# A change to a kernel

A Trainium2 kernel in raw Bass. Each change is traced through the code before it is run; then its result is given, and at the end why.

## The inputs

The reference program's inputs, by name, type and shape:

~~~text
L0_attn_a_x: float32 [16, 256, 128]
L0_attn_a_Wq: float32 [128, 128]
L0_attn_a_bq: float32 [128]
L0_attn_a_Wk: float32 [128, 128]
L0_attn_a_bk: float32 [128]
L0_attn_a_Wv: float32 [128, 128]
L0_attn_a_bv: float32 [128]
L0_attn_a_Wo: float32 [128, 128]
L0_attn_a_bo: float32 [128]
L0_attn_a_rw: float32 [16, 8, 64]
L0_attn_b_Wq: float32 [128, 128]
L0_attn_b_bq: float32 [128]
L0_attn_b_Wk: float32 [128, 128]
L0_attn_b_bk: float32 [128]
L0_attn_b_Wv: float32 [128, 128]
L0_attn_b_bv: float32 [128]
L0_attn_b_Wo: float32 [128, 128]
L0_attn_b_bo: float32 [128]
L0_ffn_wqkv: float32 [2, 128, 1536]
L0_ffn_q_scale: float32 [2, 64]
L0_ffn_k_scale: float32 [2, 64]
L0_ffn_wo: float32 [2, 512, 128]
L0_ffn_ln_g: float32 [2, 128]
L0_ffn_ln_b: float32 [2, 128]
L0_ffn_w1: float32 [2, 128, 682]
L0_ffn_b1: float32 [2, 682]
L0_ffn_w2: float32 [2, 341, 128]
L0_ffn_b2: float32 [2, 128]
~~~

## The kernel

This version passes the check below. Parts that the changes do not touch are left out, as marked.

~~~python
from contextlib import ExitStack, contextmanager
import numpy as np
import concourse.bass as bass
from concourse import mybir
F32 = mybir.dt.float32
F32R = mybir.dt.float32r
BF16 = mybir.dt.bfloat16
ACT = mybir.ActivationFunctionType
ALU = mybir.AluOpType
AX = mybir.AxisListType
P = 128
SEQS, SEQ, DIM = 16, 256, 128
TOK = SEQS * SEQ
PAIR = 2 * SEQ
PAIRS = TOK // PAIR
DEPTH = 2
HEADS, DH, WINDOW = 8, 64, 64
INNER = HEADS * DH
CHUNKS = INNER // P
HID = int(DIM * 4 * 2 / 3)
# ... lines 21 to 27 left out
    half = np.arange(0, DH, 2, dtype=np.float64)
# ... lines 29 to 56 left out
def load_block(nc, K):
    with nc.Block() as block:
        @block.sync
        def _(sp):
            sp.dma_start(K.ident[:], K.d["c_ident"]).then_inc(K.s.const_in, 16)
            sp.dma_start(K.tok[:], K.d["L0_attn_a_x"].rearrange("b (u p) c -> p (b u) c", p=P)).then_inc(K.s.x_in, 16)
            sp.dma_start(K.rot[:], K.d["c_rot"]).then_inc(K.s.const_in, 16)
            sp.dma_start(K.rsum[:, 0, 0, 0:2 * P], K.d["c_mask"]).then_inc(K.s.const_in, 16)
            sp.dma_start(K.mean_w[:], K.d["c_mean"]).then_inc(K.s.const_in, 16)
            sp.dma_start(K.cent_w[:], K.d["c_cent"]).then_inc(K.s.const_in, 16)
            sp.wait_ge(K.s.const_in, 16 * 5)
        @block.gpsimd
        def _(pool):
            for semaphore in K.s.primed:
                pool.sem_inc(semaphore, 1)
            pool.memset(K.eps[:], EPS_LN)
            pool.memset(K.ssb[:], SS_BIAS)
            pool.memset(K.rsb[:], float(20.0 * np.log(2.0)))
        @block.tensor
        def _(pe):
            pe.wait_ge(K.s.const_in, 16 * 5)
            pe.wait_ge(K.s.x_in, 16)
            for j in range(PAIRS):
                if j >= 2:
                    pe.wait_ge(K.s.xt_out, j - 1)
                for q in range(4):
                    mm = pe.transpose(K.proj[j % 2][:, q * P:(q + 1) * P], K.tok[:, 4 * j + q, :], K.ident[:])
                mm.then_inc(K.s.xt_done, 1)
        @block.vector
        def _(dve):
            dve.wait_ge(K.s.const_in, 16 * 5)
            dve.tensor_copy(K.mask[:], K.rsum[:, 0, 0, 0:2 * P])
            dve.tensor_copy(K.identb[:], K.ident[:])
            for j in range(PAIRS):
                dve.wait_ge(K.s.xt_done, j + 1)
                dve.tensor_copy(K.X[:, j * PAIR:(j + 1) * PAIR], K.proj[j % 2][:]).then_inc(K.s.xt_out, 1)
def store_block(nc, K):
    with nc.Block() as block:
        @block.vector
        def _(dve):
            for j in range(PAIRS):
                sl = slice(j * PAIR, (j + 1) * PAIR)
                dve.tensor_tensor(K.X[:, sl], K.X[:, sl], K.Y[:, sl], ALU.add).then_inc(K.s.fin_sum, 1)
            for j in range(PAIRS):
                dve.wait_ge(K.s.fin_t, j + 1)
                dve.tensor_copy(K.tok[:, 4 * j:4 * j + 4, :], K.proj[j % 2][:].rearrange("p (q c) -> p q c", c=P)).then_inc(K.s.fin_out, 1)
        @block.tensor
        def _(pe):
            for j in range(PAIRS):
                pe.wait_ge(K.s.fin_sum, j + 1)
                if j >= 2:
                    pe.wait_ge(K.s.fin_out, j - 1)
                for q in range(4):
                    t0 = j * PAIR + q * P
                    mm = pe.transpose(K.proj[j % 2][:, q * P:(q + 1) * P], K.X[:, t0:t0 + P], K.ident[:])
                mm.then_inc(K.s.fin_t, 1)
        @block.sync
        def _(sp):
            out = K.out.rearrange("b (u p) c -> p (b u) c", p=P)
            for j in range(PAIRS):
                sp.wait_ge(K.s.fin_out, j + 1)
                sp.dma_start(out[:, 4 * j:4 * j + 4, :], K.tok[:, 4 * j:4 * j + 4, :]).then_inc(K.s.stored, 16)
            sp.wait_ge(K.s.stored, 16 * PAIRS)
def norm_block(nc, K, n, add_y=False, shift=False, affine=False, split=False):
    S = K.s
# ... lines 122 to 126 left out
            def _(pool):
                pool.memset(K.lns[:], 0.0)
    with nc.Block() as block:
# ... lines 130 to 151 left out
        def _(pe):
            with pe.Fori(0, HALF_RUN) as i:
                g = n * HALF_RUN + i
                for b in range(2):
                    pe.wait_ge(S.ln_src, 2 * g + b + 1)
                    pe.wait_ge(S.ln_cent, 1 + 2 * g + b)
                    pe.matmul(K.proj[b][:], K.mean_w[:], K.lns[:, b], start=True, stop=True).then_inc(S.ln_mean, 1)
                for b in range(2):
                    pe.wait_ge(S.ln_sq, 2 * g + b + 1)
                    pe.matmul(K.sc[b][:], K.mean_w[:], K.lnq[:, b], start=True, stop=True).then_inc(S.ln_var, 1)
# ... lines 162 to 175 left out
        def _(dve):
            with dve.Fori(0, HALF_RUN) as i:
# ... lines 178 to 185 left out
                for b in range(2):
                    t0 = (i * 2 + b) * PAIR
                    sl = bass.ds(t0, PAIR)
# ... lines 189 to 194 left out
                for b in range(2):
                    if split:
                        t0 = (i * 2 + b) * PAIR
                        sl = bass.ds(t0, PAIR)
# ... lines 199 to 207 left out
    S = K.s
# ... lines 209 to 251 left out
def attention_block(nc, K, n):
    S = K.s
    pt = K.pt
# ... lines 255 to 258 left out
    slot = lambda t: 3 * (t // 2) + 2 * (t % 2)
    with nc.Block() as block:
# ... lines 261 to 283 left out
        def _(pe):
# ... lines 285 to 303 left out
            def scores(i):
# ... lines 305 to 314 left out
                for s in range(2):
                    for w in (1, 0, 3, 2):
                        first = s * SEQ + max(0, w - 1) * WINDOW
                        keys = slice(first, s * SEQ + (w + 1) * WINDOW)
                        rows = slice(s * SEQ + w * WINDOW, s * SEQ + (w + 1) * WINDOW)
                        at = s * SEQ + w // 2 * P
                        for e in range(2):
                            r = slice(e * DH, (e + 1) * DH)
                            mm = pe.matmul(K.sc[e][w % 2 * 64:w % 2 * 64 + 64, at:at + keys.stop - keys.start],
# ... lines 324 to 326 left out
            def turn_probabilities(i):
                for e in range(2):
                    pe.wait_ge(S.f_pn, 2 * TILES * n + 2 * i + e + 1)
                    pe.wait_ge((S.f_tq, S.f_tk)[e], TILES * n + min(i + LEAD, TILES))
                    for k in range(4):
                        mm = pe.transpose(pt[e][:, tokens(k)], K.prob[:, i % 2, e, k], K.ident[:])
                    mm.then_inc(S.f_pt, 1)
            def attend(i):
# ... lines 335 to 343 left out
                for s in range(2):
                    for k, (q0, q1) in enumerate(((0, P), (P, P + 64), (P + 64, SEQ))):
                        for e in range(2):
# ... lines 347 to 349 left out
                            mm = pe.matmul(K.ob[e * DH:(e + 1) * DH, s * SEQ + q0:s * SEQ + q1],
                                           K.v[:, b, 3 * s + k, hc], K.ptb[:, r, e, blk, q], start=True, stop=True)
                mm.then_inc(S.f_pv, 1)
            def turn_tile(i, j, w):
# ... lines 354 to 358 left out
                for c in range(CHUNKS):
                    mm = pe.transpose(pt[w][:, tokens(c)], K.sm[:, j % 2, w, tokens(c)], K.ident[:])
                mm.then_inc((S.f_ttq, S.f_ttk)[w], 1)
            def project(i):
                p, c = divmod(i, 4)
                pe.wait_ge(S.f_ot, TILES * n + i + 1)
                if c == 0 and p >= 1:
                    pe.wait_ge(S.f_y, PAIRS * n + p)
                pe.matmul(K.ss[:], K.wo[:, c], K.ot[:, c], start=(c == 0), stop=(c == CHUNKS - 1)).then_inc(S.f_wo, 1)
# ... lines 368 to 385 left out
        def _(dve):
# ... lines 387 to 408 left out
            def maxima(i):
                for e in range(2):
                    dve.wait_ge(S.f_sc, 2 * TILES * n + 2 * i + e + 1)
                    dve.tensor_reduce(K.nmax[:, e], blocks(K.sc[e][:]), AX.X, ALU.max, negate=True).then_inc(S.f_mx, 1)
# ... lines 413 to 417 left out
            def inverses(i):
                dve.wait_ge(S.f_ex, 2 * TILES * n + 2 * i + 2)
                dve.reciprocal(K.rden[:, i % 2], K.den[:, i % 2]).then_inc(S.f_rd, 1)
# ... lines 421 to 426 left out
            def residual(p):
                sl = slice(p * PAIR, (p + 1) * PAIR)
                dve.wait_ge(S.f_wo, TILES * n + 4 * (p + 1))
                dve.tensor_tensor(K.Y[:, sl], K.ss[:], K.Y[:, sl], ALU.add).then_inc(S.f_y, 1)
# ... lines 431 to 457 left out
        def _(act):
# ... lines 459 to 465 left out
            def exponentials(i):
                r = i % 2
                for e in range(2):
# ... lines 469 to 471 left out
                    for k in range(4):
                        ins = act.activation(K.prob[:, r, e, k], K.sc[e][:, tokens(k)], ACT.Exp,
                                             bias=K.nmax[:, e, k:k + 1], accum_out=K.den[:, r, e, k:k + 1])
# ... lines 475 to 491 left out
            def inverse_norms(j):
                act.wait_ge(S.f_cl, TILES * n + j + 1)
                act.activation(K.lss[:], K.ssc[:], ACT.Ln, scale=SS_SCALE, bias=K.ssb[:]).then_inc(S.f_ln, 1)
# ... lines 495 to 497 left out
                act.activation(K.rnt[:, j % 2], K.lss[:], ACT.Exp, scale=-0.5, bias=K.rsb[:]).then_inc(S.f_rn, 1)
            def keep_queries(j):
# ... lines 500 to 503 left out
                act.copy(K.qT[:, q % 2, :, tokens(t)], blocks(pt[0][:])).then_inc(S.f_tq, 1)
# ... lines 505 to 521 left out
        def _(pool):
            def normalise(i):
                r = i % 2
                for e in range(2):
                    pool.wait_ge(S.f_rd, TILES * n + i + 1)
                    pool.tensor_tensor(K.prob[:, r, e], K.prob[:, r, e], K.rden[:, r, e].unsqueeze(2).broadcast_to([P, 4, P]),
                                       ALU.mult).then_inc(S.f_pn, 1)
            def sums(j):
                r = j % 2
                for w in range(2):
# ... lines 532 to 534 left out
                    pool.tensor_tensor(K.sm[:, r, w], K.m1[:, r, w], K.m2[:, r, w], ALU.add).then_inc(S.f_sum, 1)
            def scale(j):
                r = j % 2
                for w in (1, 0):
                    pool.wait_ge(S.f_sum, 2 * TILES * n + 2 * j + w + 1)
                    pool.wait_ge(S.f_rn, TILES * n + j + 1)
                    pool.tensor_tensor(heads(K.sm[:, r, w]), heads(K.sm[:, r, w]),
                                       K.rnt[:, r, w * HEADS:(w + 1) * HEADS].unsqueeze(2).broadcast_to([P, HEADS, DH]),
                                       ALU.mult).then_inc(S.f_scl, 1)
            def low_parts(q):
                pool.wait_ge(S.f_hi, PAIRS * n + q + 1)
                pool.tensor_tensor(K.hlo[:, q % 2], K.hs[:, q % 2], K.hhi[:, q % 2].bitcast(F32), ALU.subtract).then_inc(S.f_lo, 1)
# ... lines 547 to 557 left out
def mlp_block(nc, K, n):
    S = K.s
# ... lines 560 to 564 left out
    with nc.Block() as block:
        @block.sync
        def _(sp):
            for k, (p0, p1) in enumerate(SHIFTS):
                c0, c1 = p0 * PAIR, p1 * PAIR
                sp.dma_start(K.shifted[0:64, c0:c1], K.Y[0:64, c0:c1]).then_inc(S.g_h[k], 16)
                sp.dma_start(K.shifted[64:128, c0:c1].rearrange("p (s t) -> p s t", t=SEQ)[:, :, 1:SEQ],
                             K.Y[64:128, c0:c1].rearrange("p (s t) -> p s t", t=SEQ)[:, :, 0:SEQ - 1]).then_inc(S.g_h[k], 16)
        @block.gpsimd
        def _(pool):
            pool.memset(K.shifted[64:128].rearrange("p (s t) -> p s t", t=SEQ)[:, :, 0:1], 0.0).then_inc(S.g_z, 1)
        @block.tensor
        def _(pe):
# ... lines 578 to 591 left out
            def up(x):
# ... lines 593 to 597 left out
                for side in (1, 0):
                    bank = (K.proj if side else K.sc)[x % 2]
# ... lines 600 to 603 left out
                    lo = side * HID + h0
                    pe.matmul(bank[0:hn, :], K.w1_hi[:, lo:lo + hn], K.hhi[:, b], start=True, stop=False)
                    pe.matmul(bank[0:hn, :], K.w1_hi[:, lo:lo + hn], K.hlo[:, b], start=False, stop=False)
                    pe.matmul(bank[0:hn, :], K.w1_lo[:, lo:lo + hn], K.hhi[:, b], start=False, stop=True).then_inc(S.up, 1)
            def down(x):
# ... lines 609 to 616 left out
                pe.matmul(K.ob[:], K.w2[0:hn, m], K.u[0:hn, x % 2], start=(m == 0), stop=(m == NM - 1)).then_inc(S.dn, 1)
# ... lines 618 to 629 left out
        def _(act):
# ... lines 631 to 636 left out
            def inverse_root(p):
                act.wait_ge(S.g_var, PAIRS * n + p + 1)
                act.activation(K.lnl[:, p % 2], var[p % 2][:], ACT.Ln, bias=K.eps[:]).then_inc(S.g_ln, 1)
# ... lines 640 to 642 left out
                act.activation(K.lnr[:, p % 2], K.lnl[:, p % 2], ACT.Exp, scale=-0.5).then_inc(S.g_rs, 1)
            def gelu(x):
# ... lines 645 to 649 left out
                act.activation(K.gl[0:hn, x % 2], K.proj[x % 2][0:hn, :], ACT.Gelu,
                               bias=K.colb[0:hn, 2 * m + 1:2 * m + 2]).then_inc(S.gl, 1)
# ... lines 652 to 660 left out
        def _(dve):
            def normal(p):
                dve.wait_ge(S.g_rs, PAIRS * n + p + 1)
                dve.scalar_tensor_tensor(K.normed[:, pair(p)], cent[p % 4][:], K.colp[:, 0:1], K.lnr[:, p % 2],
                                         ALU.mult, ALU.mult).then_inc(S.g_t, 1)
            def split(p):
# ... lines 667 to 670 left out
                dve.tensor_scalar(K.hhi[:, b], K.normed[:, pair(p)], K.colp[:, 1:2], None, ALU.add).then_inc(S.g_hi, 1)
                dve.wait_ge(S.g_hi, PAIRS * n + p + 1)
                dve.scalar_tensor_tensor(K.hlo[:, b], K.normed[:, pair(p)], K.colp[:, 1:2], K.hhi[:, b].bitcast(F32),
                                         ALU.add, ALU.subtract).then_inc(S.g_lo, 1)
            def gate(x):
# ... lines 676 to 679 left out
                if x >= 2:
                    dve.wait_ge(S.dn, UPS * n + x - 1)
                dve.scalar_tensor_tensor(K.u[0:hn, x % 2], K.sc[x % 2][0:hn, :], K.colb[0:hn, 2 * m:2 * m + 1],
                                         K.gl[0:hn, x % 2], ALU.add, ALU.mult).then_inc(S.u, 1)
            def residual(p):
                dve.wait_ge(S.dn, UPS * n + NM * (p + 1))
                dve.scalar_tensor_tensor(K.Y[:, pair(p)], K.ob[:], K.colp[:, 2:3], K.Y[:, pair(p)], ALU.add, ALU.add).then_inc(S.ff_y, 1)
# ... lines 687 to 701 left out
def linear_attention_block(nc, K, A):
    S = K.s
    d = K.d
    maps = (K.proj[0], K.proj[1], K.sc[0], K.sc[1])
    proj, kvt, num, den = K.pt[0], K.pt[1], K.ob, K.ss
    with nc.Block() as block:
        @block.gpsimd
        def _(pool):
            pool.memset(A.bd[:], 0.0).then_inc(S.a_zero, 1)
            pool.memset(A.k2[:], 0.0)
            pool.memset(A.v[:], 1.0)
            pool.memset(A.eps[:], A_EPS)
        @block.sync
        def _(sp):
# ... lines 716 to 719 left out
            sp.dma_start(A.bv[:], d["L0_attn_a_bv"].partition_broadcast(P)).then_inc(S.a_in, 16)
# ... lines 721 to 725 left out
        def _(dve):
            dve.wait_ge(S.a_in, 16 * (9 + A_HEADS))
            dve.tensor_copy(A.w_hi[:], A.w[:, 0:3]).then_inc(S.a_whi, 1)
            dve.wait_ge(S.a_whi, 1)
            dve.tensor_tensor(A.w_lo[:], A.w[:, 0:3], A.w_hi[:].bitcast(F32), ALU.subtract)
    with nc.Block() as block:
        @block.tensor
        def _(pe):
# ... lines 734 to 737 left out
            def query_key(g, w):
                sl = slice(g * PAIR, (g + 1) * PAIR)
# ... lines 740 to 743 left out
                split_product(proj[:], (A.w_hi[:, w], A.w_lo[:, w]), (K.HI[:, sl], K.LO[:, sl])).then_inc(S.a_q, 1)
            def values(g):
                pe.wait_ge(S.a_qk, 2 * g + 2)
                for t in range(4):
                    ts = slice(g * PAIR + t * P, g * PAIR + (t + 1) * P)
                    mm = split_product(proj[:, t * P:(t + 1) * P], (K.HI[:, ts], K.LO[:, ts]), (A.w_hi[:, 2], A.w_lo[:, 2]))
                mm.then_inc(S.a_q, 1)
# ... lines 751 to 770 left out
            def key_values(g, s):
# ... lines 772 to 776 left out
                for r in range(2):
                    for u in range(2):
                        for c in range(4):
                            m, t, at = 2 * c + r, 2 * s + u, (2 * s + r) * P
                            mm = pe.matmul(kvt[32 * c:32 * c + 32, at:at + P], A.v[:, b, t, m], A.kp[:, t, m * P:(m + 1) * P],
                                           start=(u == 0), stop=(u == 1))
                mm.then_inc(S.a_kv, 1)
            def turn(g):
                pe.wait_ge(S.a_kve, g + 1)
                for x in range(4):
                    mm = pe.transpose(kvt[:, x * P:(x + 1) * P], A.kvs[:, x * P:(x + 1) * P], K.ident[:])
                mm.then_inc(S.a_t, 1)
            def attend(g, s):
# ... lines 790 to 796 left out
                for kind, bank in enumerate((num, den)):
                    for r in range(2):
                        for c in range(4):
                            mm = pe.matmul(bank[32 * c:32 * c + 32, s * SEQ:(s + 1) * SEQ], A.k2[:, s, r, 2 * c + kind],
                                           A.qp[:, b, 2 * c + r, s * SEQ:(s + 1) * SEQ], start=(r == 0), stop=(r == 1))
                mm.then_inc(S.a_o, 1)
            def project(g):
                pe.wait_ge(S.a_on, g + 1)
                pe.matmul(num[:], A.w[:, 3], A.on[:], start=True, stop=True).then_inc(S.a_w, 1)
# ... lines 806 to 808 left out
            for g in range(PAIRS + 1):
                now, after, before = g < PAIRS, g + 1 < PAIRS, g >= 1
# ... lines 811 to 837 left out
        def _(act):
            act.preload_act_table_set("natural_log_exp_and_others")
            def keep(g, w):
                act.wait_ge(S.a_q, 3 * g + w + 1)
                if g >= 2:
                    act.wait_ge((S.a_fq, S.a_fk)[w], 8 * (g - 1))
                act.activation((A.q, A.k)[w][:, g % 2], proj[:], ACT.Identity, bias=A.b[:, w:w + 1]).then_inc(S.a_qk, 1)
# ... lines 845 to 853 left out
            def inverse(g):
                act.wait_ge(S.a_o, 2 * g + 2)
                act.activation(A.lnd[:], den[:], ACT.Ln, bias=A.eps[:]).then_inc(S.a_ln, 1)
# ... lines 857 to 859 left out
                act.activation(A.rd[:], A.lnd[:], ACT.Exp, scale=-1.0).then_inc(S.a_rd, 1)
            keep(0, 0)
            keep(0, 1)
            for g in range(PAIRS + 1):
                now, after, before = g < PAIRS, g + 1 < PAIRS, g >= 1
# ... lines 865 to 878 left out
        def _(pool):
            for g in range(PAIRS):
                for x in range(4):
                    a, jp = divmod(x, 2)
                    for kk in range(2):
                        j = 2 * jp + kk
                        part = A.kp[:, 2 * a:2 * a + 2, j * 256:(j + 1) * 256]
                        pool.wait_ge(S.a_kr, 8 * g + 2 * x + kk + 1)
                        pool.tensor_tensor(part, part, A.eps[:].unsqueeze(2).broadcast_to([P, 2, 256]), ALU.add).then_inc(S.a_ke, 1)
        @block.vector
        def _(dve):
            def keep_values(g):
# ... lines 891 to 893 left out
                dve.tensor_tensor(A.v[:, g % 2, :, :, 0:16], proj[:].rearrange("p (t m d) -> p t m d", t=4, d=16),
                                  A.bv[:].rearrange("p (m d) -> p m d", d=16).unsqueeze(1).broadcast_to([P, 4, A_M, 16]),
                                  ALU.add).then_inc(S.a_v, 1)
            def positive(g, x):
                a, jp = divmod(x, 2)
                for kk in range(2):
# ... lines 900 to 903 left out
                    dve.tensor_scalar(A.qp[:, g % 2, m], maps[2 + kk][:], 0.0, A_EPS, ALU.max, ALU.add).then_inc(S.a_qe, 1)
# ... lines 905 to 907 left out
            def select(g):
# ... lines 909 to 911 left out
                for r in range(2):
                    ins = dve.tensor_tensor(A.k2[:, :, r, :, 16 * r:16 * r + 16],
                                            kvt[:].rearrange("p (s r c d) -> p s r c d", s=2, r=2, d=16)[:, :, r],
                                            A.hm[:].unsqueeze(1).unsqueeze(1).broadcast_to([P, 2, A_M, 16]), ALU.mult)
                ins.then_inc(S.a_k2, 1)
            def divide(g):
# ... lines 918 to 920 left out
                dve.tensor_tensor(A.on[:], num[:], A.rd[:], ALU.mult).then_inc(S.a_on, 1)
            def residual(g):
                sl = slice(g * PAIR, (g + 1) * PAIR)
                dve.wait_ge(S.a_w, g + 1)
                dve.scalar_tensor_tensor(K.X[:, sl], num[:], A.b[:, 2:3], K.X[:, sl], ALU.add, ALU.add).then_inc(S.a_x, 1)
            keep_values(0)
            for g in range(PAIRS + 1):
                now, after, before = g < PAIRS, g + 1 < PAIRS, g >= 1
                if now:
                    positive(g, 0)
                if before:
                    select(g - 1)
                if g >= 2:
                    residual(g - 2)
# ... lines 935 to 938 left out
                if after:
                    keep_values(g + 1)
                if before:
                    divide(g - 1)
                if now:
                    keep_key_values(g)
            residual(PAIRS - 1)
B_HEADS, B_G, B_DH = 16, 16, 8
B_T = SEQ // B_HEADS
B_ROWS = 2
# ... lines 949 to 962 stand in the diff
            pool.memset(B.rd[:], 0.0)
            pool.memset(B.ks[:].bitcast(F32), 0.0)
        @block.sync
        def _(sp):
            for k, name in enumerate(("Wq", "Wk", "Wv", "Wo")):
                sp.dma_start(B.w[:, k], d["L0_attn_b_" + name]).then_inc(S.b_in, 16)
            for k, name in enumerate(("bq", "bk", "bv", "bo")):
                sp.dma_start(B.b[:, k:k + 1], d["L0_attn_b_" + name].rearrange("(p o) -> p o", o=1)).then_inc(S.b_in, 16)
            sp.dma_start(B.sel[:], d["c_sel"]).then_inc(S.b_in, 16)
            sp.dma_start(B.dm[:], d["c_dm"]).then_inc(S.b_in, 16)
        @block.vector
        def _(dve):
            dve.wait_ge(S.b_in, 16 * 10)
            dve.tensor_copy(B.w_hi[:], B.w[:, 0:3]).then_inc(S.b_whi, 1)
# ... lines 977 to 1079 stand in the diff
            def spread(q):
                pe.wait_ge(S.b_z, q + 1)
                for ah in range(2):
# ... lines 1083 to 1134 stand in the diff
                                            src.unsqueeze(3).broadcast_to([P, 4, 4, B_T]),
# ... lines 1136 to 1188 stand in the diff
        self.x_in = new("x_in")
        self.xt_done = new("xt_done")
        self.xt_out = new("xt_out")
        self.fin_sum = new("fin_sum")
        self.fin_t = new("fin_t")
        self.fin_out = new("fin_out")
        self.stored = new("stored")
        self.ln_src = new("ln_src")
        self.ln_mean = new("ln_mean")
        self.ln_cent = new("ln_cent")
        self.ln_sq = new("ln_sq")
# ... lines 1200 to 1202 left out
        self.ln_nrm = new("ln_nrm")
# ... lines 1204 to 1206 left out
        self.w_hi = new("w_hi")
# ... lines 1208 to 1253 left out
        self.dn = new("dn")
# ... lines 1255 to 1268 left out
        self.a_t = new("a_t")
        self.a_k2 = new("a_k2")
        self.a_o = new("a_o")
        self.a_ln = new("a_ln")
        self.a_rd = new("a_rd")
        self.a_on = new("a_on")
        self.a_w = new("a_w")
        self.a_x = new("a_x")
        self.b_in = new("b_in")
        self.b_whi = new("b_whi")
        self.b_full = new("b_full")
# ... lines 1280 to 1286 stand in the diff
        self.b_ex = new("b_ex")
        self.b_rd = new("b_rd")
        self.b_rc = new("b_rc")
        self.b_rs = new("b_rs")
        self.b_kh = new("b_kh")
        self.b_tr = new("b_tr")
        self.b_mx = new("b_mx")
        self.b_r = new("b_r")
        self.b_z = new("b_z")
# ... lines 1296 to 1303 stand in the diff
    with ExitStack() as ctx:
        def sb(name, shape, dt=F32):
            return ctx.enter_context(nc.sbuf_tensor(f"ffn{rep}_" + name, shape, dt))
        K.wqkv_hi = sb("wqkv_hi", [P, 3, INNER], F32R)
        K.wqkv_lo = sb("wqkv_lo", [P, 3, INNER], F32R)
        K.w1_hi = sb("w1_hi", [P, 6 * P], F32R)[:, 0:2 * HID]
        K.w1_lo = sb("w1_lo", [P, 6 * P], F32R)[:, 0:2 * HID]
        K.wo = sb("wo", [P, CHUNKS, P])
        K.w2 = sb("w2", [P, 3, P])
        K.colb = sb("colb", [P, 6])
        K.cols = sb("cols", [P, 4, DH])
        K.tab = sb("tab", [P, 2, 4, DH])
        K.hhi = sb("hhi", [P, 2, PAIR], F32R)
        K.hlo = sb("hlo", [P, 2, PAIR], F32R)
        K.v = sb("v", [P, 2, 6, INNER])
        K.ss16 = sb("ss16", [P, 2 * HEADS])
        K.ssc = sb("ssc", [P, 2 * HEADS])
        K.lss = sb("lss", [P, 2 * HEADS])
        K.rnt = sb("rnt", [P, 2, 2 * HEADS])
        K.nmax = sb("nmax", [P, 2, 4])
        K.den = sb("den", [P, 2, 2, 4])
        K.rden = sb("rden", [P, 2, 2, 4])
        K.prob = sb("prob", [P, 2, 2, 4, P])
        K.ptb = sb("ptb", [P, 2, 2, 4, P])
        K.ot = sb("ot", [P, CHUNKS, PAIR])
        K.m1, K.m2, K.sm = K.pa, K.pb, K.rsum
        K.sq, K.hs = K.rn[:, 0], K.rn[:, 1]
        K.qT = sb("qT", [P, 2, CHUNKS, PAIR])
        K.kT = sb("kT", [P, 2, CHUNKS, PAIR])
        K.normed, K.shifted = (x[:].rearrange("p b c t -> p (b c t)") for x in (K.qT, K.kT))
        K.stage = K.v[:].rearrange("p a b c -> p (a b c)")
        K.stage1 = K.ot[:].rearrange("p a b -> p (a b)")[:, 0:2 * HID]
        with nc.Block() as block:
            @block.gpsimd
            def _(pool):
                pool.memset(K.hs, 0.0)
        with nc.Fori(0, DEPTH) as l:
# ... lines 1341 to 1344 left out
def linear_attention(nc, K):
    with ExitStack() as ctx:
        def sb(name, shape, dt=F32):
            return ctx.enter_context(nc.sbuf_tensor("linear_" + name, shape, dt))
        A = Bag()
# ... lines 1350 to 1352 left out
        A.bv = sb("bv", [P, P])
        A.hm = sb("hm", [P, 16])
        A.bd = sb("bd", [P, 4 * A_F])
        A.w_hi = sb("w_hi", [P, 3, P], F32R)
        A.w_lo = sb("w_lo", [P, 3, P], F32R)
# ... lines 1358 to 1365 left out
        A.rd = sb("rd", [P, PAIR])
        A.on = sb("on", [P, PAIR])
        linear_attention_block(nc, K, A)
def column_attention(nc, K):
    with ExitStack() as ctx:
        def sb(name, shape, dt=F32):
            return ctx.enter_context(nc.sbuf_tensor("column_" + name, shape, dt))
        B = Bag()
        B.w = sb("w", [P, 4, P])
        B.b = sb("b", [P, 4])
        B.bs = sb("bs", [P, 2])
        B.w_hi = sb("w_hi", [P, 3, P], F32R)
        B.w_lo = sb("w_lo", [P, 3, P], F32R)
        B.full = sb("full", [P, 2, PAIR])
        B.hi = sb("hi", [P, 2, PAIR], F32R)
        B.lo = sb("lo", [P, 2, PAIR], F32R)
        B.qs = sb("qs", [P, 2, B_G, B_RUN], F32R)
        B.ks = sb("ks", [P, 2, B_G, B_RUN], F32R)
        B.kh = sb("kh", [P, 2, B_RUN // B_T, SEQ], F32R)
        B.E = sb("E", [P, 8, 2, SEQ])
        B.nm = sb("nm", [P, 8, 2])
        B.dn = sb("dn", [P, 8, 2])
        B.rd = sb("rd", [P, 4, 4, 2, 4])
        B.r = sb("r", [P, SEQ])
# ... lines 1390 to 1397 stand in the diff
    with nc.sbuf_tensor(stage + "_HI", [P, TOK], F32R) as K.HI, nc.sbuf_tensor(stage + "_LO", [P, TOK], F32R) as K.LO:
        yield
def build(nc, d, out):
    with ExitStack() as ctx:
        K = Bag()
        K.d, K.out = d, out
        K.s = Semaphores(lambda name: ctx.enter_context(nc.semaphore(name)))
        def sb(name, shape, dt=F32):
            return ctx.enter_context(nc.sbuf_tensor(name, shape, dt))
        def ps(name):
            return ctx.enter_context(nc.psum_tensor(name, [P, 512], F32))
        K.X = sb("X", [P, TOK])
        K.Y = sb("Y", [P, TOK])
        K.tok = K.Y[:].rearrange("p (j c) -> p j c", c=P)
        K.ident = sb("ident", [P, P])
        K.identb = sb("identb", [P, P], BF16)
        K.rot = sb("rot", [P, 2, 4, DH])
        K.mask = sb("mask", [P, 2 * P], BF16)
        K.mean_w = sb("mean_w", [P, P])
        K.cent_w = sb("cent_w", [P, P])
        K.eps = sb("eps", [P, 1])
        K.ssb = sb("ssb", [P, 1])
        K.rsb = sb("rsb", [P, 1])
        K.colp = sb("colp", [P, 3])
        K.rn = sb("rn", [P, 2, 2, PAIR])
        K.pa = sb("pa", [P, 2, 2, PAIR])
        K.pb = sb("pb", [P, 2, 2, PAIR])
        K.rsum = sb("rsum", [P, 2, 2, PAIR])
        K.lns, K.lnd, K.lnq, K.lnl, K.lnr, K.lnf, K.lng = (
            K.pa[:, 0], K.pa[:, 1], K.pb[:, 0], K.pb[:, 1], K.rsum[:, 0], K.rsum[:, 1], K.rn[:, 0])
        K.gl = K.pa[:, 0]
        K.u = K.pa[:, 1]
        K.proj = [ps("proj0"), ps("proj1")]
        K.sc = [ps("sc0"), ps("sc1")]
        K.pt = [ps("pt0"), ps("pt1")]
        K.ss, K.ob = ps("ss"), ps("ob")
# ... lines 1434 to 1447 left out
OUT_SHAPE = (SEQS, SEQ, DIM)
def kernel(**inputs):
# ... lines 1450 to 1453 left out
    d = {k: nc.dram_tensor(k, a.shape, mybir.dt.from_np(a.dtype), kind="ExternalInput").ap() for k, a in arrays.items()}
# ... lines 1455 to 1458 left out
~~~

## The check

Each version is built for the chip and then run in the instruction-level simulator with its race detector on. The run must end, and the outputs must be finite and agree with the reference within bounds. A version can fail by a data race, a semaphore race, a deadlock, NaN or inf, wrong values, a read of memory that it has not written, or a refusal by the build. The simulator fills memory that was never written with NaN and refuses most reads of bytes that still belong to an earlier tile. The race detector takes semaphore waits and drains, with what follows from them, as order. Queue order serves between TensorE's matmuls and transposes, except in the row-tile case below; on another engine it does not order a compute instruction's write after an earlier compute instruction's read, whatever the distance. It also counts as data races, when nothing orders them, two engines on one PSUM bank and 32-partition quadrant, reads included; two matmuls from different row tiles of one tiling mode into one bank and quadrant; and two Pool instructions in which different Q7 cores both read or both write the same 16 partitions, the cores being counted from each operand's start partition. A wait on an engine's compute instruction covers its earlier compute instructions. Most reads of SBUF or PSUM bytes last written under another tensor's name are refused, padding included.

## Change 1, to the kernel above

~~~diff
--- before.py
+++ after.py
@@ -949,14 +949,16 @@
 B_RUN = SEQ // B_ROWS
 B_STEP = P // B_ROWS
 B_PER = 4 // B_ROWS
-B_ORDER = (0, 2, 1, 3)
-B_LOADS = 16 * 8 * B_ROWS
+B_HALVES = ((0, 2), (1, 3))
+B_WRITES = 16 * 4 * 4
+B_LOADS = 16 * 8
 B_SCALE = float(np.float32(1.0 / np.sqrt(DIM)))
 def column_attention_block(nc, K, B):
     S = K.s
     d = K.d
     score_banks = (K.proj[0], K.proj[1], K.sc[0], K.sc[1])
     row_banks = (K.ss, K.pt[1])
+    written, loaded = (S.b_out0, S.b_out1), (S.b_ld0, S.b_ld1)
     with nc.Block() as block:
         @block.gpsimd
         def _(pool):
@@ -977,103 +979,104 @@
             dve.tensor_scalar(B.bs[:], B.b[:, 0:2], B_SCALE, None, ALU.mult)
             dve.wait_ge(S.b_whi, 1)
             dve.tensor_tensor(B.w_lo[:], B.w[:, 0:3], B.w_hi[:].bitcast(F32), ALU.subtract)
-    with nc.Block() as block:
-        @block.tensor
-        def _(pe):
-            with pe.Fori(0, PAIRS) as g:
-                sl = bass.ds(g * PAIR, PAIR)
-                for j in range(3):
-                    bank = (K.proj[0], K.proj[1], K.sc[0])[j]
-                    pe.wait_ge(S.b_full, 1 + 3 * g + j)
-                    pe.matmul(bank[:], B.w_hi[:, j], K.HI[:, sl], start=True, stop=False)
-                    pe.matmul(bank[:], B.w_hi[:, j], K.LO[:, sl], start=False, stop=False)
-                    pe.matmul(bank[:], B.w_lo[:, j], K.HI[:, sl], start=False, stop=True).then_inc(S.b_proj, 1)
-        @block.vector
-        def _(dve):
-            with dve.Fori(0, PAIRS) as g:
-                sl = bass.ds(g * PAIR, PAIR)
-                for j in range(2):
-                    dve.wait_ge(S.b_proj, 3 * g + j + 1)
-                    dve.wait_ge(S.b_lo, 1 + 2 * g + j)
-                    dve.tensor_scalar(B.full[:, j], K.proj[j][:], B_SCALE, B.bs[:, j:j + 1], ALU.mult, ALU.add).then_inc(S.b_full, 1)
-                dve.wait_ge(S.b_proj, 3 * g + 3)
-                dve.tensor_scalar(K.Y[:, sl], K.sc[0][:], B.b[:, 2:3], None, ALU.add).then_inc(S.b_full, 1)
-        @block.scalar
-        def _(act):
-            with act.Fori(0, PAIRS) as g:
-                for j in range(2):
-                    act.wait_ge(S.b_full, 1 + 3 * g + j + 1)
-                    act.wait_ge(S.b_out, 1 + 64 * g)
-                    act.copy(B.hi[:, j], B.full[:, j]).then_inc(S.b_hi, 1)
-        @block.gpsimd
-        def _(pool):
-            with pool.Fori(0, PAIRS) as g:
-                for j in range(2):
-                    pool.wait_ge(S.b_hi, 2 * g + j + 1)
-                    pool.tensor_tensor(B.lo[:, j], B.full[:, j], B.hi[:, j].bitcast(F32), ALU.subtract).then_inc(S.b_lo, 1)
-        @block.sync
-        def _(sp):
-            with sp.Fori(0, PAIRS) as g:
-                sl = bass.ds(g * PAIR, PAIR)
-                for j in range(2):
-                    sp.wait_ge(S.b_lo, 1 + 2 * g + j + 1)
-                    sp.dma_start(B.scr[2 * j, :, sl], B.hi[:, j].bitcast(F32)).then_inc(S.b_out, 16)
-                    sp.dma_start(B.scr[2 * j + 1, :, sl], B.lo[:, j].bitcast(F32)).then_inc(S.b_out, 16)
-            sp.wait_ge(S.b_out, 1 + 64 * PAIRS)
+    bank = lambda g, j: score_banks[j] if g == 0 else K.ob
     with nc.Block() as block:
         @block.sync
         def _(sp):
-            def load(q, s, landed):
+            def write(g):
+                for j in range(2):
+                    sp.wait_ge(S.b_lo, 2 * g + j + 1)
+                    for k, half in enumerate((B.hi, B.lo)):
+                        for u in range(4):
+                            s, r = divmod(u, 2)
+                            sp.dma_start(B.scr[2 * j + k, :, 2 * g + s, r].rearrange("x g t -> g x t"),
+                                         half[:, j, u * B_RUN:(u + 1) * B_RUN].bitcast(F32).rearrange("(g x) t -> g x t", x=B_DH)
+                                         ).then_inc(written[g % 2], 16)
+            def load(q):
+                g, s = q // 2, q % 2
+                sp.wait_ge(written[g % 2], B_WRITES * (g // 2 + 1))
+                if q >= 2:
+                    sp.wait_ge(S.b_sc, 16 * (q - 2) + 16)
                 for r in range(B_ROWS):
-                    toks = bass.ds(q * SEQ + r * B_RUN, B_RUN)
-                    for c in range(4):
-                        rows = slice(r * B_STEP + c * B_DH, r * B_STEP + (c + 1) * B_DH)
-                        for dst, part in ((B.qs[rows, s], c % 2), (B.ks[rows, s], 2 + c // 2)):
-                            sp.dma_start(dst.bitcast(F32), B.scr[part, :, toks].rearrange(
-                                "(g x) t -> x g t", x=B_DH)).then_inc(landed, 16)
-            load(0, 0, S.b_ld0)
-            load(1, 1, S.b_ld1)
-            with sp.Fori(0, PAIRS - 1) as i:
-                for s in range(2):
-                    q = 2 * i + s
-                    sp.wait_ge(S.b_sc, 1 + 16 * q + 16)
-                    load(q + 2, s, (S.b_ld0, S.b_ld1)[s])
+                    for c in range(2):
+                        for part, dst in ((c, (c, c + 2)), (2 + c, (2 * c, 2 * c + 1))):
+                            tile = B.qs if part < 2 else B.ks
+                            for e in dst:
+                                rows = slice(r * B_STEP + e * B_DH, r * B_STEP + (e + 1) * B_DH)
+                                sp.dma_start(tile[rows, s].bitcast(F32), B.scr[part, :, q, r]).then_inc(loaded[s], 16)
+            write(0)
+            load(0)
+            load(1)
+            write(1)
+            for i in range(PAIRS - 1):
+                load(2 * i + 2)
+                if i + 2 < PAIRS:
+                    write(i + 2)
+                load(2 * i + 3)
         @block.gpsimd
         def _(pool):
-            for q in range(SEQS):
+            def parts(g):
+                for j in range(2):
+                    pool.wait_ge(S.b_full, 3 * g + j + 1)
+                    if g >= 1:
+                        pool.wait_ge(written[(g - 1) % 2], B_WRITES * ((g - 1) // 2 + 1))
+                    pool.tensor_copy(B.hi[:, j], B.full[:, j]).then_inc(S.b_hi, 1)
+                    pool.wait_ge(S.b_hi, 2 * g + j + 1)
+                    pool.tensor_tensor(B.lo[:, j], B.full[:, j], B.hi[:, j].bitcast(F32), ALU.subtract).then_inc(S.b_lo, 1)
+            def reorder(q):
                 s = q % 2
-                pool.wait_ge((S.b_ld0, S.b_ld1)[s], B_LOADS * (q // 2 + 1))
-                pool.wait_ge(S.b_sc, 1 + 16 * max(q - 1, 0))
+                pool.wait_ge(loaded[s], B_LOADS * (q // 2 + 1))
+                if q >= 2:
+                    pool.wait_ge(S.b_sc, 16 * (q - 2) + 16)
                 pool.tensor_copy(B.kh[:, s].rearrange("p a (g t) -> p a g t", t=B_T),
                                  B.ks[:, s].rearrange("p g (a t) -> p a g t", t=B_T)).then_inc(S.b_kh, 1)
+            parts(0)
+            parts(1)
+            reorder(0)
+            reorder(1)
+            for i in range(PAIRS - 1):
+                if i + 2 < PAIRS:
+                    parts(i + 2)
+                reorder(2 * i + 2)
+                reorder(2 * i + 3)
         @block.tensor
         def _(pe):
-            def row_sums(q, s, G):
-                pe.wait_ge(S.b_rd, 4 * q + G + 1)
-                if G == 0 and not (isinstance(q, int) and q == 0):
-                    pe.wait_ge(S.b_rc, q)
-                bank = row_banks[s]
+            def product(g, j):
+                sl = slice(g * PAIR, (g + 1) * PAIR)
+                if 3 * g + j > 3:
+                    pe.wait_ge(S.b_full, 3 * g + j)
+                pe.matmul(bank(g, j)[:], B.w_hi[:, j], K.HI[:, sl], start=True, stop=False)
+                pe.matmul(bank(g, j)[:], B.w_hi[:, j], K.LO[:, sl], start=False, stop=False)
+                pe.matmul(bank(g, j)[:], B.w_lo[:, j], K.HI[:, sl], start=False, stop=True).then_inc(S.b_proj, 1)
+            def scores(q, G, h):
+                if G == 0 and h == 0:
+                    pe.wait_ge(loaded[q % 2], B_LOADS * (q // 2 + 1))
+                    pe.wait_ge(S.b_kh, q + 1)
+                    if q == 0:
+                        pe.wait_ge(S.b_full, 3)
+                for n, c in enumerate(B_HALVES[h]):
+                    r, at = c // B_PER, c % B_PER * 4 + G
+                    rows = slice(r * B_STEP, r * B_STEP + 4 * B_DH)
+                    if q or G:
+                        pe.wait_ge(S.b_ex, 32 * q + 8 * G + 4 * h + 2 * n - 6)
+                    for bt in range(2):
+                        mm = pe.matmul(score_banks[c][:, bt * SEQ:(bt + 1) * SEQ],
+                                       B.kh[rows, q % 2, at, bt * P:(bt + 1) * P],
+                                       B.qs[rows, q % 2, :, at * B_T:(at + 1) * B_T], start=True, stop=True)
+                    mm.then_inc(S.b_sc, 1)
+            def row_sums(q, G, h):
+                pe.wait_ge(S.b_rd, 8 * q + 2 * G + h + 1)
+                if G == 0 and h == 0 and q >= 2:
+                    pe.wait_ge(S.b_rc, q - 1)
                 for bt in range(2):
-                    for c in B_ORDER:
-                        mm = pe.matmul(bank[32 * c:32 * c + 4, 0:SEQ], B.rd[:, G, c, bt], B.E[:, 4 * (G % 2) + c, bt],
+                    for c in B_HALVES[h]:
+                        mm = pe.matmul(row_banks[q % 2][32 * c:32 * c + 4, 0:SEQ], B.rd[:, G, c, bt], B.E[:, 4 * (G % 2) + c, bt],
                                        start=(G == 0 and bt == 0), stop=(G == 3 and bt == 1))
                 mm.then_inc(S.b_rs, 1)
-            def scores(q, s, half, G):
-                if G == 0:
-                    pe.wait_ge((S.b_ld0, S.b_ld1)[s], B_LOADS * (half + 1))
-                    pe.wait_ge(S.b_kh, q + 1)
-                for n, c in enumerate(B_ORDER):
-                    r, at = c // B_PER, c % B_PER * 4 + G
-                    rows = slice(r * B_STEP, r * B_STEP + 4 * B_DH)
-                    pe.wait_ge(S.b_ex, 8 + 32 * q + 8 * G + 2 * n - 6)
-                    for bt in range(2):
-                        mm = pe.matmul(score_banks[c][:, bt * SEQ:(bt + 1) * SEQ],
-                                       B.kh[rows, s, at, bt * P:(bt + 1) * P],
-                                       B.qs[rows, s, :, at * B_T:(at + 1) * B_T], start=True, stop=True)
-                    mm.then_inc(S.b_sc, 1)
             def turn(q):
-                pe.wait_ge(S.b_rc, 1 + q + 1)
-                pe.wait_ge(S.b_o, 1 + q)
+                pe.wait_ge(S.b_rc, q + 1)
+                if q >= 1:
+                    pe.wait_ge(S.b_x, q)
                 for ah in range(2):
                     mm = pe.transpose(K.pt[0][:, ah * P:(ah + 1) * P], B.r[:, ah * P:(ah + 1) * P], K.ident[:])
                 mm.then_inc(S.b_tr, 1)
@@ -1083,52 +1086,63 @@
                     mm = pe.matmul(K.pt[0][:, SEQ:2 * SEQ], B.sel[:, ah], B.z[:, ah], start=(ah == 0), stop=(ah == 1))
                 mm.then_inc(S.b_r, 1)
             def project(q):
-                pe.wait_ge(S.b_o, 1 + q + 1)
-                pe.wait_ge(S.b_x, 1 + q)
-                pe.matmul(K.ob[:, 0:SEQ], B.w[:, 3], B.o, start=True, stop=True).then_inc(S.b_wo, 1)
-            def sequence(q, s, half, after):
-                scores(q, s, half, 0)
-                if after:
-                    row_sums(q - 1, 1 - s, 3)
-                scores(q, s, half, 1)
-                row_sums(q, s, 0)
-                if after:
-                    turn(q - 1)
-                scores(q, s, half, 2)
-                row_sums(q, s, 1)
-                if after:
-                    spread(q - 1)
-                scores(q, s, half, 3)
-                row_sums(q, s, 2)
-                if after:
-                    project(q - 1)
-            sequence(0, 0, 0, False)
-            with pe.Fori(0, PAIRS - 1) as i:
-                for s in (1, 0):
-                    sequence(2 * i + 2 - s, s, i + 1 - s, True)
-            sequence(SEQS - 1, 1, PAIRS - 1, True)
-            row_sums(SEQS - 1, 1, 3)
+                pe.wait_ge(S.b_o, q + 1)
+                pe.matmul(K.pt[0][:, 0:SEQ], B.w[:, 3], B.o[:], start=True, stop=True).then_inc(S.b_wo, 1)
+            for g in range(2):
+                for j in range(3):
+                    product(g, j)
+            for q in range(SEQS):
+                for G in range(4):
+                    before = (q, G - 1) if G else (q - 1, 3)
+                    scores(q, G, 0)
+                    if before[0] >= 0:
+                        row_sums(*before, 0)
+                    scores(q, G, 1)
+                    g = (q + 3) // 2
+                    if 2 <= g < PAIRS:
+                        if q % 2 and G <= 1:
+                            product(g, G)
+                        if q % 2 == 0 and G == 0:
+                            product(g, 2)
+                    if q >= 1 and G >= 1:
+                        (turn, spread, project)[G - 1](q - 1)
+                    if before[0] >= 0:
+                        row_sums(*before, 1)
+            row_sums(SEQS - 1, 3, 0)
+            row_sums(SEQS - 1, 3, 1)
             turn(SEQS - 1)
             spread(SEQS - 1)
             project(SEQS - 1)
         @block.vector
         def _(dve):
-            def maxima(q, G):
-                for n, c in enumerate(B_ORDER):
-                    dve.wait_ge(S.b_sc, 1 + 16 * q + 4 * G + n + 1)
+            def keep(g, j):
+                dve.wait_ge(S.b_proj, 3 * g + j + 1)
+                if j == 2:
+                    dve.tensor_scalar(K.Y[:, g * PAIR:(g + 1) * PAIR], bank(g, j)[:], B.b[:, 2:3], None, ALU.add).then_inc(S.b_full, 1)
+                    return
+                if g >= 1:
+                    dve.wait_ge(S.b_lo, 2 * (g - 1) + j + 1)
+                dve.tensor_scalar(B.full[:, j], bank(g, j)[:], B_SCALE, B.bs[:, j:j + 1], ALU.mult, ALU.add).then_inc(S.b_full, 1)
+            def maxima(q, G, h):
+                for n, c in enumerate(B_HALVES[h]):
+                    dve.wait_ge(S.b_sc, 16 * q + 4 * G + 2 * h + n + 1)
                     dve.tensor_reduce(B.nm[:, 4 * (G % 2) + c], score_banks[c][:].rearrange("p (b a) -> p b a", b=2),
                                       AX.X, ALU.max, negate=True).then_inc(S.b_mx, 1)
-            def inverses(q, G):
-                dve.wait_ge(S.b_ex, 8 + 32 * q + 8 * G + 8)
-                dve.wait_ge(S.b_rs, 1 + 4 * q + G)
-                dve.reciprocal(B.rd[:, G, :, :, G], B.dn[:, 4 * (G % 2):4 * (G % 2) + 4]).then_inc(S.b_rd, 1)
-            def take(q, s):
-                dve.wait_ge(S.b_rs, 2 + 4 * q + 4)
-                dve.wait_ge(S.b_tr, 1 + q)
-                dve.tensor_copy(B.r[:], row_banks[s][:, 0:SEQ]).then_inc(S.b_rc, 1)
+            def inverses(q, G, h):
+                dve.wait_ge(S.b_ex, 32 * q + 8 * G + 4 * h + 4)
+                if q >= 1:
+                    dve.wait_ge(S.b_rs, 8 * (q - 1) + 2 * G + h + 1)
+                k = 4 * (G % 2) + h
+                dve.reciprocal(B.rd[:, G, h:4:2, :, G], B.dn[:, k:k + 3:2]).then_inc(S.b_rd, 1)
+            def take(q):
+                dve.wait_ge(S.b_rs, 8 * q + 8)
+                if q >= 1:
+                    dve.wait_ge(S.b_tr, q)
+                dve.tensor_copy(B.r[:], row_banks[q % 2][:, 0:SEQ]).then_inc(S.b_rc, 1)
             def widen(q):
-                dve.wait_ge(S.b_tr, 1 + q + 1)
-                dve.wait_ge(S.b_r, 1 + q)
+                dve.wait_ge(S.b_tr, q + 1)
+                if q >= 1:
+                    dve.wait_ge(S.b_r, q)
                 for ah in range(2):
                     src = K.pt[0][:, ah * P:(ah + 1) * P].rearrange("p (c k) -> p c k", k=32)[:, :, 0:4]
                     ins = dve.tensor_tensor(B.z[:, ah].rearrange("p (c k t) -> p c k t", c=4, k=4),
@@ -1136,53 +1150,53 @@
                                             B.dm[:].unsqueeze(1).unsqueeze(1).broadcast_to([P, 4, 4, B_T]), ALU.mult)
                 ins.then_inc(S.b_z, 1)
             def weigh(q):
-                dve.wait_ge(S.b_r, 1 + q + 1)
-                dve.wait_ge(S.b_wo, 1 + q)
-                dve.tensor_tensor(B.o, K.pt[0][:, SEQ:2 * SEQ], K.Y[:, bass.ds(q * SEQ, SEQ)], ALU.mult).then_inc(S.b_o, 1)
+                dve.wait_ge(S.b_r, q + 1)
+                dve.wait_ge(S.b_full, 3 * (q // 2) + 3)
+                if q >= 1:
+                    dve.wait_ge(S.b_wo, q)
+                dve.tensor_tensor(B.o[:], K.pt[0][:, SEQ:2 * SEQ], K.Y[:, q * SEQ:(q + 1) * SEQ], ALU.mult).then_inc(S.b_o, 1)
             def residual(q):
-                sl = bass.ds(q * SEQ, SEQ)
-                dve.wait_ge(S.b_wo, 1 + q + 1)
-                dve.scalar_tensor_tensor(K.X[:, sl], K.ob[:, 0:SEQ], B.b[:, 3:4], K.X[:, sl], ALU.add, ALU.add).then_inc(S.b_x, 1)
-            def sequence(q, s, after):
-                maxima(q, 0)
-                if after:
-                    inverses(q - 1, 3)
-                maxima(q, 1)
-                inverses(q, 0)
-                if after:
-                    take(q - 1, 1 - s)
-                maxima(q, 2)
-                inverses(q, 1)
-                if after:
-                    widen(q - 1)
-                maxima(q, 3)
-                inverses(q, 2)
-                if after:
-                    weigh(q - 1)
-                    residual(q - 1)
-            sequence(0, 0, False)
-            with dve.Fori(0, PAIRS - 1) as i:
-                for s in (1, 0):
-                    sequence(2 * i + 2 - s, s, True)
-            sequence(SEQS - 1, 1, True)
-            inverses(SEQS - 1, 3)
-            take(SEQS - 1, 1)
+                sl = slice(q * SEQ, (q + 1) * SEQ)
+                dve.wait_ge(S.b_wo, q + 1)
+                dve.scalar_tensor_tensor(K.X[:, sl], K.pt[0][:, 0:SEQ], B.b[:, 3:4], K.X[:, sl], ALU.add, ALU.add).then_inc(S.b_x, 1)
+            for g in range(2):
+                for j in range(3):
+                    keep(g, j)
+            for q in range(SEQS):
+                for G in range(4):
+                    before = (q, G - 1) if G else (q - 1, 3)
+                    for h in range(2):
+                        if before[0] >= 0:
+                            inverses(*before, h)
+                        maxima(q, G, h)
+                    if q >= 1:
+                        (take, widen, weigh, residual)[G](q - 1)
+                    g = (q + 3) // 2
+                    if 2 <= g < PAIRS:
+                        if q % 2 and G <= 1:
+                            keep(g, G)
+                        if q % 2 == 0 and G == 0:
+                            keep(g, 2)
+            inverses(SEQS - 1, 3, 0)
+            inverses(SEQS - 1, 3, 1)
+            take(SEQS - 1)
             widen(SEQS - 1)
             weigh(SEQS - 1)
             residual(SEQS - 1)
         @block.scalar
         def _(act):
             act.preload_act_table_set("exp_and_others")
-            with act.Fori(0, SEQS) as q:
+            for q in range(SEQS):
                 for G in range(4):
-                    for n, c in enumerate(B_ORDER):
-                        slot = 4 * (G % 2) + c
-                        act.wait_ge(S.b_mx, 16 * q + 4 * G + n + 1)
-                        if n == 0:
-                            act.wait_ge(S.b_rs, 1 + 4 * q + G)
-                        for bt in range(2):
-                            act.activation(B.E[:, slot, bt], score_banks[c][:, bt * SEQ:(bt + 1) * SEQ], ACT.Exp,
-                                           bias=B.nm[:, slot, bt:bt + 1], accum_out=B.dn[:, slot, bt:bt + 1]).then_inc(S.b_ex, 1)
+                    for h in range(2):
+                        for n, c in enumerate(B_HALVES[h]):
+                            slot = 4 * (G % 2) + c
+                            act.wait_ge(S.b_mx, 16 * q + 4 * G + 2 * h + n + 1)
+                            if n == 0 and (q or G >= 2):
+                                act.wait_ge(S.b_rs, 8 * q + 2 * G + h - 3)
+                            for bt in range(2):
+                                act.activation(B.E[:, slot, bt], score_banks[c][:, bt * SEQ:(bt + 1) * SEQ], ACT.Exp,
+                                               bias=B.nm[:, slot, bt:bt + 1], accum_out=B.dn[:, slot, bt:bt + 1]).then_inc(S.b_ex, 1)
 class Semaphores:
     def __init__(self, new):
         self.const_in = new("const_in")
@@ -1280,7 +1294,8 @@
         self.b_proj = new("b_proj")
         self.b_lo = new("b_lo")
         self.b_hi = new("b_hi")
-        self.b_out = new("b_out")
+        self.b_out0 = new("b_out0")
+        self.b_out1 = new("b_out1")
         self.b_ld0 = new("b_ld0")
         self.b_ld1 = new("b_ld1")
         self.b_sc = new("b_sc")
@@ -1296,8 +1311,7 @@
         self.b_o = new("b_o")
         self.b_wo = new("b_wo")
         self.b_x = new("b_x")
-        self.primed = (self.ln_cent, self.ln_nrm, self.b_full, self.b_lo, self.b_out, self.b_sc, self.b_rc,
-                       self.b_tr, self.b_wo, self.b_x, self.b_r, self.b_o, self.b_rs, self.b_rs) + 8 * (self.b_ex,)
+        self.primed = (self.ln_cent, self.ln_nrm)
 class Bag:
     pass
 def ffn(nc, K, rep):
@@ -1390,8 +1404,8 @@
         B.z = sb("z", [P, 2, SEQ])
         B.sel = sb("sel", [P, 2, P])
         B.dm = sb("dm", [P, B_T])
-        B.o = B.full[:, 0, 0:SEQ]
-        B.scr = nc.dram_tensor("qk_parts", [4, P, TOK], F32, kind="Internal").ap()
+        B.o = sb("o", [P, SEQ])
+        B.scr = nc.dram_tensor("qk_parts", [4, B_DH, SEQS, B_ROWS, B_G, B_RUN], F32, kind="Internal").ap()
         column_attention_block(nc, K, B)
 @contextmanager
 def split_parts(nc, K, stage):
~~~

### Trace

1. The diff, hunk by hunk.
 - Constants: `B_ORDER` becomes `B_HALVES`, `B_WRITES = 256` is new, and `B_LOADS` goes from `16 * 8 * B_ROWS` to `16 * 8`. `written` and `loaded` name semaphore pairs.
 - The separate projection block goes. Its work moves into `product`, `keep`, `parts` and `write`; for g=0 it uses `score_banks`, later `K.ob`.
 - Sync: `write(g)` puts B.hi and B.lo into the reshaped `B.scr`; `load(q)` fills B.qs and B.ks.
 - Pool: `parts` splits B.full; `reorder` fills B.kh.
 - PE, DVE and ACT: loops are unrolled and groups cut in halves, with changed counts on b_sc, b_ex, b_rs, b_rd, b_rc, b_tr, b_x and b_o. `project` moves to K.pt[0].
 - Semaphores: b_out becomes b_out0 and b_out1; the b_ primings go.
 - Allocation: B.o gets its own tile and B.scr a 6-D shape.

2. Projection. `product(1, 0)` has index 3, so no wait, and it is the first writer of K.ob. `product(1, 1)` waits b_full >= 4, which is `keep(1, 0)`. `product(2, 0)` waits 6, which is `keep(1, 2)`. For g=0 the banks are proj0, proj1 and sc0; the first scores wait b_full >= 3. K.ob reuse closes.

3. B.full and its parts. `keep(1, 0)` waits b_lo >= 1, the end of the pool's reads of full half 0. `parts(1)` waits `written[0] >= 256` before overwriting B.hi. `write(0)` issues 2 (j) × 2 (halves) × 4 (u) = 16 DMAs, each adding 16, so 256. This agrees with `B_WRITES`. `write(2)` adds to the same semaphore only after b_lo >= 5, from `parts(2)`, which the pool reaches after `parts(1)` and after `reorder(0)`. That pair is sound.

4. The addresses of the write. The source is `half[...]...rearrange("(g x) t -> g x t", x=B_DH)`, an SBUF view whose dim 1 steps one partition and dim 0 steps eight. The Trainium skill's DMA rules warn that a non-leading SBUF dim stepping partitions builds and runs but mis-addresses. The two leading source dims are jointly one run of 128 partitions, so whether the fault arises depends on whether the builder merges them. The printed lines do not settle that. It stays a risk, not a finding.

5. Does the load count agree with its waits? `load(q)` runs r over 2, c over 2, two `(part, dst)` entries, and `for e in dst` over 2. That is 16 DMAs, each `.then_inc(loaded[s], 16)`: 256 per sequence. Cross-check by coverage: r has 2 row groups, e has 4 values, and there are two tiles, so 2 × 4 × 2 = 16 destinations. The waits are `pool.wait_ge(loaded[s], B_LOADS * (q // 2 + 1))` and the same on PE, with `B_LOADS = 128`.
 The old constant was 16 × 8 × 2 = 256 for 2 × 4 × 2 DMAs. The number of DMAs did not halve, but the constant did.

6. First trip. `load(0)` issues 16 DMAs without any wait between them. `reorder(0)` passes at loaded[0] = 128, half of the total. The skill's DMA page says each DMA's increments come from up to 16 engines that finish independently, and that completion is not FIFO per issuing engine. So the value 128 can be made from any mix of the 256 increments. The wait does not identify even the first eight DMAs.
 `reorder(0)` then reads all 128 partitions of `B.ks[:, s]`, rows 64 to 95 included, which come from the r=1 DMAs. PE `scores(0, 0, 0)` with c=2 reads B.qs rows 64 to 95 under the same half count.

7. Does another wait repair it? PE also waits `b_kh >= 1`, but that comes from `reorder(0)`, which has the same half wait. The pool has no other wait on load(0). For q=2 the threshold is 256, which load(0) alone supplies: load(2)'s data need not have landed at all. At q=14 the threshold is 1024, while the earlier seven loads of that slot already give 1792. The suspicion holds from the first trip to the last. The same gap leaves the reads of B.ks and B.qs unordered with the DMA writes.

8. Score and exponential counts. Scores wait `32q + 8G + 4h + 2n - 6`; at q=0, G=1, h=0, n=0 that is 2, the two exponentials of bank 0. At G=1, h=1, n=1 it is 8, the last pair. ACT waits b_rs >= `8q + 2G + h - 3`, which at G=2, h=0 is 1, the row sums of G=0, h=0, freeing E. `inverses` waits b_ex >= 4 for the first half, and its `h:4:2` picks c = 0, 2 or 1, 3. All agree.

9. K.pt[0]. `turn(q)` waits b_x >= q, so `residual(q-1)` has finished. `project(q)` waits b_o >= q+1, after `weigh(q)` read the bank. `residual(q)` waits b_wo >= q+1. No bank overlap is seen there. `row_sums` at q=2 waits b_rc >= 1, matching the row bank's reuse.

10. Cycles. At q=1, G=0 PE issues `product(2, 0)` before `row_sums(0, 3, 1)`, and DVE does `take(0)` (b_rs >= 8) before `keep(2, 0)`. The product needs only b_full >= 6, already met. At G=1 `product(2, 1)` needs b_full >= 7, from `keep(2, 0)`, which follows `take(0)`; no cycle. Short load waits only let things run earlier, so they cause no hang.

11. Weighing. The certain fault is `B_LOADS = 128` against 256 increments. It is met first at the wait itself, `reorder(0)`'s wait on loaded[0], which different DMAs' increments can satisfy; the data race on B.ks follows one instruction later. The forecast is a semaphore race, with the data race as the close alternative and the SBUF pattern of step 4 as a lesser risk.

Verdict before the run: it fails with a semaphore race (chance of passing: 3 in 100).

### Result

The version was refused by the build.

~~~text
AssertionError: Cannot rearrange SBTensorHandle or PSumTensorHandle across different partitions
  line 1409, in column_attention: column_attention_block(nc, K, B)
  line 984, in column_attention_block: @block.sync
  line 1007, in _: write(0)
  line 993, in write: half[:, j, u * B_RUN:(u + 1) * B_RUN].bitcast(F32).rearrange("(g x) t -> g x t", x=B_DH)
~~~

## Trying a fix

The assertion refuses a rearrange of an SBUF view across partitions. Line 993, reached from `write(0)` at line 1007, splits the 128 partitions of `half` with `"(g x) t -> g x t"`, x=8; the change added it. Step 4 left this open. The store must keep partitions in one leading dimension, so the split belongs on DRAM. `B.scr` can hold [P, B_RUN] per part, sequence and row, and `load` can split there, as the kernel before the change did. Sixteen stores per pair then remain. Separately, step 5's count holds: 2 × 2 × 2 × 2 = 16 loads add 256, while `B_LOADS` is 128, so its waits pass early and must be mended too.

~~~diff
--- before.py
+++ after.py
@@ -952,5 +952,5 @@
 B_HALVES = ((0, 2), (1, 3))
 B_WRITES = 16 * 4 * 4
-B_LOADS = 16 * 8
+B_LOADS = 16 * 8 * B_ROWS
 B_SCALE = float(np.float32(1.0 / np.sqrt(DIM)))
 def column_attention_block(nc, K, B):
@@ -990,6 +990,6 @@
                         for u in range(4):
                             s, r = divmod(u, 2)
-                            sp.dma_start(B.scr[2 * j + k, :, 2 * g + s, r].rearrange("x g t -> g x t"),
-                                         half[:, j, u * B_RUN:(u + 1) * B_RUN].bitcast(F32).rearrange("(g x) t -> g x t", x=B_DH)
+                            sp.dma_start(B.scr[2 * j + k, 2 * g + s, r],
+                                         half[:, j, u * B_RUN:(u + 1) * B_RUN].bitcast(F32)
                                          ).then_inc(written[g % 2], 16)
             def load(q):
@@ -1004,5 +1004,6 @@
                             for e in dst:
                                 rows = slice(r * B_STEP + e * B_DH, r * B_STEP + (e + 1) * B_DH)
-                                sp.dma_start(tile[rows, s].bitcast(F32), B.scr[part, :, q, r]).then_inc(loaded[s], 16)
+                                sp.dma_start(tile[rows, s].bitcast(F32), B.scr[part, q, r].rearrange(
+                                    "(g x) t -> x g t", x=B_DH)).then_inc(loaded[s], 16)
             write(0)
             load(0)
@@ -1406,5 +1407,5 @@
         B.dm = sb("dm", [P, B_T])
         B.o = sb("o", [P, SEQ])
-        B.scr = nc.dram_tensor("qk_parts", [4, B_DH, SEQS, B_ROWS, B_G, B_RUN], F32, kind="Internal").ap()
+        B.scr = nc.dram_tensor("qk_parts", [4, SEQS, B_ROWS, P, B_RUN], F32, kind="Internal").ap()
         column_attention_block(nc, K, B)
 @contextmanager
~~~

Stores match as [128, 128] on both sides, and loads as [8, 16, 128]. Partition 8g + x still reaches row x, group g, and the scratch keeps its size. `B_WRITES` stays 256 for 16 stores, and `B_LOADS` becomes 256 for 16 loads. The later write and load increments are ordered after the waits that count earlier ones. The remaining risk is a second fault in the restructured PE, DVE and Pool schedule that the refusal hid. Chance of passing: 84 in 100.

The patched version passed the check.

The run confirms the two repairs together, the move of the split to DRAM and the larger `B_LOADS`; it was in the simulator, not on a chip. Moving the split to DRAM cures the refusal and keeps the 16 stores per pair. It gives up the unbroken (g, t) run per x that the change's `B.scr` offered each load: a row now gathers 16 pieces of 128 elements, as before the change. `B_LOADS` was not tested alone; its need rests on the recount.

## Why change 1 failed

The deciding rule comes from the message itself: the builder refuses a view of an `SBTensorHandle` or `PSumTensorHandle` that is rearranged across different partitions. The Trainium skill's DMA page has a related rule, that the partition comes from dim 0 only, but says that such a pattern builds and runs; here the view check stops it earlier. Before the change the stores took `B.hi[:, j]` and `B.lo[:, j]` with dim 0 whole, and the regrouping was done on `B.scr`, in DRAM.

On a chip. The build refuses this version, so no program exists and nothing reaches a chip.

The trace in hindsight. Step 4 quoted the right line and the right hazard, then set it down as "a risk, not a finding", supposing the builder might merge the two dims. A build refusal was not weighed. The `rearrange` itself asks for partition dim 0 to be split. The other printed SBUF and PSUM rearranges leave `p` alone or, as in `K.qT[:].rearrange("p b c t -> p (b c t)")`, regroup only free dims. That contrast marked the new operand as unlike its neighbours. Step 11 then ranked a run-time fault above one that precedes any run.

The count in steps 5 to 7 holds on recount, and the shortfall is a second fault in the code. No run shows its result: the refusal came first, and the patched version already has `B_LOADS = 16 * 8 * B_ROWS`.

To carry over. When a change rearranges a view of an SBUF or PSUM tensor, as when it moves a channel regrouping from the DRAM side of a DMA to its SBUF side, check first whether the rearrange splits or reorders the partition dim. A refusal there precedes any semaphore fault.
